# A change to a kernel

A Trainium2 kernel in raw Bass. Each change is traced through the code before it is run; then its result is given, and at the end why.

## The inputs

From the reference program:

~~~python
kernel_name = 'mk_audio_tower_d2_tok_audfeat1024_r4_a8d014'
~~~

The reference program's inputs, by name, type and shape:

~~~text
x: float32 [64, 32, 125]
L0_tok_W: float32 [256, 512]
L0_attn_W_qkv: float32 [256, 4096]
L0_attn_W_out: float32 [2048, 256]
L0_ffn_router_w: float32 [256, 8]
L0_ffn_w1: float32 [8, 256, 704]
L0_ffn_v1: float32 [8, 256, 704]
L0_ffn_w2: float32 [8, 704, 256]
L0_ffn_bias: float32 [256]
L1_attn_w_attn: float32 [256, 768]
L1_attn_b_attn: float32 [768]
L1_attn_la_attn: float32 [256, 16]
L1_attn_lb_attn: float32 [16, 768]
L1_attn_w_proj: float32 [256, 256]
L1_attn_b_proj: float32 [256]
L1_attn_la_proj: float32 [256, 16]
L1_attn_lb_proj: float32 [16, 256]
L1_attn_kv_scale: float32 []
L1_attn_kv_zero_point: float32 []
L1_ffn_W1: float32 [1024, 256]
L1_ffn_b1: float32 [1024]
L1_ffn_W2: float32 [256, 1024]
L1_ffn_b2: float32 [256]
~~~

## The kernel

This version passes the check below. Parts that the changes do not touch are left out, as marked.

~~~python
from contextlib import ExitStack
import concourse.bass as bass
from concourse import mybir
F32 = mybir.dt.float32
BF16 = mybir.dt.bfloat16
I32 = mybir.dt.int32
U32 = mybir.dt.uint32
ALU = mybir.AluOpType
ACT = mybir.ActivationFunctionType
AX = mybir.AxisListType
RMAX = bass.bass_isa.ReduceOp.max
P = 128
B, S, D = 64, 15, 256
T = B * S
NC = 2
TC = T // NC
GRP = 4 * S
NG = T // GRP
GC = NG // NC
GP = 64
NT = T // 120
DK = D // P
# ... lines 23 to 25 left out
NE, F = 8, 704
WE_COLS = DK * 2 * F + 6 * D
W2_AT = DK * 2 * F
EPS = 1e-5
MAGIC = 1.5 * 2.0 ** 23
TOPK = 2
NH1, HD1 = 16, 16
NU = NT // 2
# ... lines 34 to 40 stand in the diff
def build(nc, a, out):
    ctx = ExitStack()
    with ctx:
        def sb(name, shape, dt=F32):
            return ctx.enter_context(nc.sbuf_tensor(name, shape, dt))
        def sem(name):
            return ctx.enter_context(nc.semaphore(name))
        ps = ctx.enter_context(nc.psum_tensor("ps", [P, 8, 512], F32))
        h = sb("h", [P, DK, T])
        hn_flat = sb("hn", [P, DK * NG * GP])
        hn = hn_flat[:, :].rearrange("p (k g t) -> p k g t", k=DK, g=NG)
        hn_dense = hn_flat[:, 0:DK * T].rearrange("p (k t) -> p k t", k=DK)
        ident = sb("ident", [P, P])
        mean_w = sb("mean_w", [P, P])
        eps = sb("eps", [P, 1])
        rstd = sb("rstd", [TT, NC, 4])
        probe = sb("probe", [1, 12])
        experts = sb("experts", [P, NE, WE_COLS])
        arena = sb("arena", [P, 12352])
        def cut(n0, n):
            return arena[:, n0:n0 + n]
        QT_AT, KT_AT, PT_AT, V_AT, OT_AT, S_AT = 0, 1920, 2880, 3840, 5888, 7808
        MASK_AT, WQKV_AT, WOUT_AT = 9856, 10816, 11840
        xp = cut(0, 3840).rearrange("p (c k t) -> p c k t", c=NC, k=KT_TOK)
        w_tok = cut(S_AT, 1024).rearrange("p (k d) -> p k d", k=KT_TOK)
        pe_sb = sb("pe_sb", [P, DK, S])
        ln_xc = cut(V_AT, 1920).rearrange("p (c k t) -> p c k t", c=NC, k=DK)
        ln_sq = cut(V_AT + 1920, 1920).rearrange("p (c k t) -> p c k t", c=NC, k=DK)
        qT = cut(QT_AT, 1920).rearrange("p (g h q) -> p g h q", g=NG, h=2)
        kB = cut(KT_AT, 960).rearrange("p (g r k) -> p g r k", g=GC, r=2)
        pT = cut(PT_AT, 960).rearrange("p (g q) -> p g q", g=GC)
        vB = cut(V_AT, 2048).rearrange("p (g d) -> p g d", g=NG)
        oT = cut(OT_AT, 1920).rearrange("p (h t) -> p h t", h=2)
        sc = cut(S_AT, 2048).rearrange("p (c g r k) -> p c g r k", c=NC, g=GC, r=2)
        mask0 = cut(MASK_AT, 960).rearrange("p (n r k) -> p n r k", n=NPAIR, r=2)
        w_qkv = cut(WQKV_AT, 1024).rearrange("p (k n) -> p k n", k=DK)
        w_out = cut(WOUT_AT, 512).rearrange("p (h n) -> p h n", h=2)
        stat0 = sb("stat0", [P, NC, 3, GC * 2])
        hs = nc.dram_tensor("hs", (T, D), F32, kind="Internal").ap()
        ys = nc.dram_tensor("ys", (TOPK * T + NSLOT * P, D), F32, kind="Internal").ap()
        hn_rows = cut(0, 2048).rearrange("p (t d) -> p t d", t=NT)
        x_in_sb = cut(2048, 512).rearrange("p (b d) -> p b d", b=2)
        x_T = cut(2560, 512).rearrange("p (b k s) -> p b k s", b=2, k=DK)
        hid = cut(3072, 2 * F).rearrange("p (b f) -> p b f", b=2)
        hid_T = cut(4480, 1536).rearrange("p (b f s) -> p b f s", b=2, f=6)
        y_sb = cut(6016, 512).rearrange("p (b d) -> p b d", b=2)
# ... lines 87 to 92 stand in the diff
        prob = small(8, 64).rearrange("p (t e) -> p t e", t=NT)
        norm = small(72, 16).rearrange("p (n t) -> p n t", n=2)
        rank = small(88, 64).rearrange("p (t e) -> p t e", t=NT)
        chosen = small(152, 72).rearrange("p (t e) -> p t e", e=NE)
        pick = small(224, 128).rearrange("p (n t e) -> p n t e", n=TOPK, t=NT)
        n_tiles = small(352, 8)
        ends_by = small(360, 64).rearrange("p (e j) -> p e j", e=NE)
        ends = small(424, 8)
        begins = small(432, 8)
# ... lines 102 to 129 stand in the diff
        w_proj = cut(0, 512).rearrange("p (k n) -> p k n", k=DK)
        lora_att_a, lora_att_b = arena[0:LORA, 512:768], arena[0:LORA, 768:1536]
        lora_proj_a, lora_proj_b = arena[0:LORA, 1536:1792], arena[0:LORA, 1792:2048]
        small1 = cut(12160, 80)
        b_qk, b_proj, b_up, b_down = small1[:, 0:4], small1[:, 4:6], small1[:, 6:14], small1[:, 14:16]
        kv_scale, kv_zero, parity, mask1 = small1[:, 16:17], small1[:, 17:18], small1[:, 18:20], small1[:, 20:80]
        wide = experts[:, :, :].rearrange("p e n -> p (e n)")
# ... lines 137 to 143 left out
        sc1_parts = [lay(18048, 4096), cut(6528, 4096)]
        sc1 = [part.rearrange("p (b j a r k) -> p b j a r k", b=2, j=4, a=4, r=2) for part in sc1_parts]
        sc1_rows = [part.rearrange("p (b n k) -> p b n k", b=2, k=GP) for part in sc1_parts]
# ... lines 147 to 152 left out
        stat1 = cut(3840, 384).rearrange("p (u s n) -> p u s n", u=NU, s=3)
# ... lines 154 to 164 left out
        wqkv_in, wout_in, expert_in = sem("wqkv_in"), sem("wout_in"), sem("expert_in")
# ... lines 166 to 180 left out
        route_step, route_exp, count_done = sem("route_step"), sem("route_exp"), sem("count_done")
        places_set, hot_set = sem("places_set"), sem("hot_set")
        turned_to_slots, rows_in_set, rows_out_set, experts_set = (
            sem("turned_to_slots"), sem("rows_in_set"), sem("rows_out_set"), sem("experts_set"))
        x_loaded, y_stored = ([sem(f"{name}{b}") for b in range(2)] for name in ("x_loaded", "y_stored"))
        x_turned, x_copied = sem("x_turned"), sem("x_copied")
# ... lines 187 to 192 stand in the diff
        late_zeroed = sem("late_zeroed")
        proj1_done, qk1_copied, k1_step, k1_set = (
            sem("proj1_done"), sem("qk1_copied"), sem("k1_step"), sem("k1_set"))
        v1_done, v1_biased, v1_step, v1_copied = sem("v1_done"), sem("v1_biased"), sem("v1_step"), sem("v1_copied")
        inv_set = sem("inv_set")
        s1_done, s1_masked, s1_max, s1_less = sem("s1_done"), sem("s1_masked"), sem("s1_max"), sem("s1_less")
# ... lines 199 to 211 left out
        def bank(b, n=TC):
            return ps[:, b, 0:n]
        def ln_pe(pe, l, c, wait_h):
            wait_h(pe, c)
            for k in range(DK):
                mm = pe.matmul(bank(4 + c), mean_w[:, :], h[:, k, c * TC:(c + 1) * TC],
                               start=(k == 0), stop=(k == DK - 1))
            mm.then_inc(ln_mean, 1)
        def ln_pe_var(pe, l, c):
            pe.wait_ge(ln_sq_set, 2 * l + c + 1)
            for t in range(4):
                for k in range(DK):
                    mm = pe.matmul(ps[0:TT, 6 + c, t:t + 1], ln_sq[:, c, k, t * TT:(t + 1) * TT], mean_w[:, 0:1],
                                   start=(k == 0), stop=(k == DK - 1))
            mm.then_inc(ln_var, 1)
        def keep_warm(pe, n, b=7):
            for _ in range(n):
                pe.matmul(bank(b, P), mean_w[:, :], mean_w[:, :], start=True, stop=True)
# ... lines 230 to 237 left out
        def ln_dve_center(dve, l, c, wait_h):
            wait_h(dve, c)
            dve.wait_ge(ln_mean, 2 * l + c + 1)
            dve.tensor_tensor(ln_xc[:, c, :, :], h[:, :, c * TC:(c + 1) * TC],
                              bank(4 + c).unsqueeze(1).broadcast_to([P, DK, TC]), ALU.subtract).then_inc(ln_xc_set, 1)
# ... lines 243 to 259 left out
        def ln_act_sqrt(act, l, c):
            act.wait_ge(ln_var, 2 * l + c + 1)
            act.activation(rstd[:, c, :], ps[0:TT, 6 + c, 0:4], ACT.Sqrt, bias=eps[0:TT, 0:1]).then_inc(ln_sd_set, 1)
# ... lines 263 to 278 left out
        def _(sp):
# ... lines 280 to 290 left out
            sp.dma_start(experts[:, 0, :], a["experts"][0]).then_inc(expert_in, 16)
# ... lines 292 to 298 left out
            sp.dma_start(experts[:, 1, :], a["experts"][1]).then_inc(expert_in, 16)
            with sp.Fori(2, NPAIR) as i:
# ... lines 301 to 304 left out
                sp.dma_start(experts[:, i, :], a["experts"][i]).then_inc(expert_in, 16)
            next_out_weights(NPAIR - 1)
            sp.wait_ge(wo_done, 4 * NPAIR)
            sp.dma_start(route_const, a["route_const"]).then_inc(route_const_in, 16)
# ... lines 309 to 311 left out
            sp.wait_ge(expert_in, 16 * NE)
            for b in range(2):
                sp.wait_ge(x_loaded[b], 16)
            sp.wait_ge(rows_stored, 16)
            sp.dma_start(w_att, a["w_att"]).then_inc(att1_in, 16)
            sp.dma_start(cut(0, 512), a["w_proj"]).then_inc(att1_in, 16)
# ... lines 318 to 324 stand in the diff
                    sp.dma_start(y_got[0:TT, n, 4 * c:4 * c + 4, :],
                                 ys[r0:r0 + TC, :].rearrange("(t p) d -> p t d", p=TT)).then_inc(got[c], 16)
            sp.wait_ge(down_done, NSLOT)
            sp.dma_start(b_v, a["b_v"]).then_inc(bv_in, 16)
            sp.dma_start(w_up, a["w_up"]).then_inc(ffn1_in, 16)
# ... lines 330 to 335 left out
        def _(pe):
            pe.wait_ge(ones_set, 3)
            keep_warm(pe, 12)
            for c in range(NC):
                if c == 1:
                    pe.wait_ge(x_late_in, 16)
                for k in range(KT_TOK):
                    if c == 0 and k % 2 == 0:
                        pe.wait_ge(tok_in[k // 2], 32)
                    for m in range(DK):
                        mm = pe.matmul(bank(2 * c + m), w_tok[:, k, m * P:(m + 1) * P], xp[:, c, k, :],
# ... lines 347 to 356 left out
            def project_qk(i, c, first, banks):
# ... lines 358 to 456 left out
            for c in range(NC):
                pe.wait_ge(hn_set, 2 + c + 1)
                for t in range(4 * c, 4 * c + 4):
                    for k in range(DK):
                        mm = pe.matmul(ps[0:TT, 4, t * NE:(t + 1) * NE], hn_dense[:, k, t * TT:(t + 1) * TT],
                                       router[:, k, :], start=(k == 0), stop=(k == DK - 1))
                mm.then_inc(logits_done, 1)
            for t in range(NT):
                for k in range(DK):
                    mm = pe.transpose(ps[0:TT, t // 2, (t % 2) * D + k * P:(t % 2) * D + (k + 1) * P],
# ... lines 467 to 470 left out
            pos = ps[0:TT, 5, 0:(NT + 1) * NE].rearrange("p (t e) -> p t e", e=NE)
            pe.matmul(pos, ones[:, :], chosen[:, NT, :].unsqueeze(1).broadcast_to([TT, NT + 1, NE]),
                      start=True, stop=False, skip_group_check=True)
            for t in range(NT):
                pe.matmul(pos[:, t + 1:NT + 1, :], ones[:, :],
                          chosen[:, t, :].unsqueeze(1).broadcast_to([TT, NT - t, NE]),
# ... lines 477 to 480 left out
            for i in range(TOPK * NT):
                if i % NT == 0:
                    pe.wait_ge(hot_set, i // NT + 1)
                mm = pe.matmul(ps[:, 6, 0:2 * NSLOT], row_hot[0:TT, i, :],
                               tile_hot[0:TT, i, :, :].rearrange("p w s -> p (w s)"),
                               start=(i == 0), stop=(i == TOPK * NT - 1))
            mm.then_inc(turned_to_slots, 1)
            keep_warm(pe, 18)
            def turn_rows(u, b):
                pe.wait_ge(x_loaded[b], 16 * u + 16)
                for k in range(DK):
# ... lines 492 to 505 stand in the diff
                    pe.wait_ge(hidT_a, t)
                    pe.wait_ge(hidT_b, t)
                for f in range(6):
                    n = min(P, F - f * P)
                    mm = pe.transpose(ps[0:n, 4 + f // 4, (f % 4) * P:(f % 4 + 1) * P],
                                      hid[:, b, f * P:f * P + n], ident[:, :])
                    if f in (3, 5):
                        mm.then_inc(hid_turned, 1)
            def down(t, b, first=False):
                e = expert_at(t)
                pe.wait_ge(hidT_a, t + 1)
                pe.wait_ge(hidT_b, t + 1)
                if first:
# ... lines 519 to 528 stand in the diff
                e = expert_at(t)
                pe.wait_ge(x_copied, t + 1)
                if at > 0:
                    pe.wait_ge(gelu_done, 2 * t)
                up(t, b, e, (0, 1))
                if at > 0:
                    turn_hidden(t - 1, 1 - b, at == 1)
                up(t, b, e, (2, 3))
                if at != 3:
                    turn_rows(u + b, 1 - b)
# ... lines 539 to 554 stand in the diff
                    pe.matmul(ps[:, 2 * k + n, 0:384], lora_att_a[:, k * P:(k + 1) * P],
                              lora_att_b[:, n * 384:(n + 1) * 384], start=True, stop=True)
                mm = pe.matmul(bank(4 + k, D), lora_proj_a[:, k * P:(k + 1) * P], lora_proj_b, start=True, stop=True)
            mm.then_inc(lora_done, 1)
            keep_warm(pe, 16)
            pe.wait_ge(lora_added, 1)
            for t in range(NT):
# ... lines 562 to 564 left out
                for m in range(DK):
                    mm = pe.transpose(ps[:, 2 * (t // 4) + m, (t % 4) * TT:(t % 4 + 1) * TT],
# ... lines 567 to 575 left out
            def project_qk1(c):
                pe.wait_ge(hn_set, 4 + c + 1)
                for n in range(4):
                    if c == 1 and n >= 2:
                        pe.wait_ge(qk1_copied, 4 + n - 1)
                    for k in range(DK):
                        mm = pe.matmul(bank(n if c == 0 else 5 + 2 * (n % 2)), w_att[:, k, n * P:(n + 1) * P],
                                       hn[:, k, c * GC:(c + 1) * GC, 0:GRP], start=(k == 0), stop=(k == DK - 1))
                    mm.then_inc(proj1_done, 1)
            def values1(c):
                pe.wait_ge(hn_set, 4 + c + 1)
                for t in range(4 * c, 4 * c + 4):
                    if c == 1 and t % 2 == 0:
                        pe.wait_ge(v1_biased, t // 2 - 1)
                    for k in range(DK):
                        mm = pe.matmul(ps[:, 4 + 2 * (t // 2 % 2), (t % 2) * D:(t % 2 + 1) * D],
                                       hn[:, k, 2 * t:2 * t + 2, :], w_att[:, k, 2 * D:3 * D],
# ... lines 593 to 595 left out
            def scores1(u):
# ... lines 597 to 602 left out
                for n in range(8):
                    al, f, half = n // 4, n // 2 % 2, n % 2
                    g = 4 * u + 2 * al + half
                    for j in range(4):
                        at = (al * 2 + f) * 2 * GRP
# ... lines 608 to 690 left out
        def _(act):
# ... lines 692 to 715 left out
            def copy_probs(n, first=False):
                for b in range(2):
# ... lines 718 to 720 left out
                    act.activation(pT[:, 4 * b:4 * b + 4, :], bank(4 + b), ACT.Copy).then_inc(pt_copied, 1)
# ... lines 722 to 724 left out
            def copy_values(i, first):
# ... lines 726 to 730 left out
                for half in range(2):
                    for r in range(2):
                        ins = act.activation(
                            vB[64 * r:64 * r + 64, half:8:2, 64 * r:64 * r + 64],
                            ps[64 * half:64 * half + 64, 1, 0:512].rearrange("p (t r d) -> p t r d", t=4, r=2)[:, :, r, :],
                            ACT.Copy)
                ins.then_inc(v_copied[0], 1)
            def copy_out(n, c):
                for b in range(2):
                    act.wait_ge(pv_done, 2 * n + b + 1)
                    t0 = c * TC + b * 4 * GRP
                    act.activation(oT[:, :, t0:t0 + 4 * GRP].rearrange("p h (g q) -> p g h q", g=4),
                                   bank(6 + b).rearrange("p (g h q) -> p g h q", g=4, h=2),
                                   ACT.Copy).then_inc(ot_copied, 1)
# ... lines 745 to 760 left out
            with act.Fori(1, NPAIR) as i:
# ... lines 762 to 770 left out
            act.wait_ge(route_step, LOGITS_LESS)
            act.activation(prob, prob, ACT.Exp).then_inc(route_exp, 1)
            load_table(act, ACT.Gelu)
            for n in range(NT // 2):
                act.wait_ge(rows_turned, n + 1)
                act.activation(hn_rows[0:TT, 2 * n:2 * n + 2, :], ps[0:TT, n, :], ACT.Copy).then_inc(rows_copied, 1)
# ... lines 777 to 802 stand in the diff
            for c in range(NC):
                ln_act_sqrt(act, 2, c)
            def copy_qk1(c):
                for n in range(4):
                    act.wait_ge(proj1_done, 4 * c + n + 1)
                    src = bank(n if c == 0 else 5 + 2 * (n % 2)).rearrange("p (g t) -> p g t", g=GC)
# ... lines 809 to 814 left out
            def part_keys1(c):
                act.wait_ge(k1_step, 4 * c + 4)
                for r in range(2):
                    i = act.activation(k1[:, r, :, c * TC:(c + 1) * TC], kq[:, c, :, :], ACT.Copy,
                                       scale=parity[:, r:r + 1])
                i.then_inc(k1_set, 1)
            def copy_values1(c):
                act.wait_ge(v1_step, 4 * c + 4)
                act.wait_ge(lay_zeroed, 3)
                for half in range(2):
                    for r in range(2):
                        i = act.activation(
                            v1B[64 * r:64 * r + 64, GC * c + half:GC * (c + 1):2, :, HD1 * r:HD1 * (r + 1)],
                            v1[64 * half:64 * half + 64, 4 * c:4 * c + 4, :]
                            .rearrange("p t (n r d) -> p t n r d", r=2, d=HD1)[:, :, :, r, :], ACT.Copy)
                i.then_inc(v1_copied, 1)
            def exps1(u):
                act.wait_ge(*less1(u))
                part = sc1_rows[u // 2][:, u % 2, :, 0:GRP]
                act.activation(part, part, ACT.Exp).then_inc(exp1_done, 1)
            def copy_probs1(u):
                for n in range(4):
                    act.wait_ge(t1_done, 4 * u + n + 1)
                    act.activation(pT1[:, u % 2, n // 2, 4 * (n % 2):4 * (n % 2) + 4, :], ps[:, 4 + n % 2, :],
                                   ACT.Copy).then_inc(pt1_copied, 1)
            def copy_out1(u):
                act.wait_ge(pv1_done, u + 1)
                act.activation(oT1[:, :, u * 4 * GRP:(u + 1) * 4 * GRP], bank(6 + u % 2), ACT.Copy).then_inc(ot1_copied, 1)
# ... lines 843 to 863 left out
            for w, (wide_w, wide_q) in enumerate(((w_up, w_up_q), (w_down, w_down_q))):
                act.wait_ge(w_rounded, w + 1)
                act.activation(wide_q.rearrange("p k n -> p (k n)"), wide_w, ACT.Copy, bias=-MAGIC).then_inc(w_q_set, 1)
# ... lines 867 to 880 left out
            for m in range(HM):
                act.wait_ge(hid_rounded, m + 1)
                act.activation(hid_q[:, m, :], hid1[:, m, :], ACT.Copy, bias=-MAGIC).then_inc(hid_q_set, 1)
        @block.vector
        def _(dve):
            dve.memset(mean_w[:, :], 1.0 / D).then_inc(ones_set, 1)
            dve.memset(eps[:, :], EPS).then_inc(ones_set, 1)
            dve.memset(hn[:, :, :, GRP:GP], 0.0).then_inc(hn_zeroed, 1)
            dve.wait_ge(pe_in, 16)
            for c in range(NC):
                for m in range(DK):
                    dve.wait_ge(tok_done, 2 * c + m + 1)
                    dve.tensor_tensor(h[:, m, c * TC:(c + 1) * TC].rearrange("p (b s) -> p b s", s=S),
                                      bank(2 * c + m).rearrange("p (b s) -> p b s", s=S),
                                      pe_sb[:, m, :].unsqueeze(1).broadcast_to([P, TC // S, S]),
                                      ALU.add).then_inc(h_added, 1)
# ... lines 897 to 905 left out
            def mask_and_max(i, c, first):
# ... lines 907 to 912 left out
                for b in range(2):
                    dve.wait_ge(s_done, 2 * n + b + 1)
                    dve.tensor_tensor(
                        sc[0:120, c, 4 * b:4 * b + 4, :, 0:GRP],
                        ps[0:120, 2 + b, 0:TC].rearrange("p (g r k) -> p g r k", g=4, r=2),
                        mask0[0:120, i, :, :].unsqueeze(1).broadcast_to([120, 4, 2, GRP]), ALU.add).then_inc(s_masked, 1)
# ... lines 919 to 922 left out
            def sums(i, c):
                n = 2 * i + c
                dve.wait_ge(exp_done, n + 1)
                dve.tensor_reduce(stat0[0:120, c, 1, :], rows(c), AX.X, ALU.add).then_inc(sum_done, 1)
# ... lines 927 to 940 left out
            def add_out(i, c, last=False):
                n = 2 * i + c
                for m in range(DK):
                    dve.wait_ge(wo_done, 2 * n + m + 1)
                    part = h[:, m, c * TC:(c + 1) * TC]
                    dve.tensor_tensor(part, bank(m if last else 4 + m), part, ALU.add).then_inc(h_added, 1)
# ... lines 947 to 961 left out
            with dve.Fori(1, NPAIR) as i:
# ... lines 963 to 971 left out
            def step(ins):
                nonlocal steps
                steps += 1
                ins.then_inc(route_step, 1)
                dve.wait_ge(route_step, steps)
            def over(x, axis, shape):
                return x.unsqueeze(axis).broadcast_to(shape)
            dve.wait_ge(logits_done, NC)
            logits = ps[0:TT, 4, 0:NT * NE].rearrange("p (t e) -> p t e", t=NT)
            dve.wait_ge(route_const_in, 32)
            step(dve.tensor_reduce(top, logits, AX.X, ALU.max))
            step(dve.tensor_tensor(prob, logits, over(top, 2, [TT, NT, NE]), ALU.subtract))
            assert steps == LOGITS_LESS
            dve.wait_ge(route_exp, 1)
            step(dve.tensor_reduce(norm[:, 0, :], prob, AX.X, ALU.add))
            step(dve.reciprocal(norm[:, 1, :], norm[:, 0, :]))
            step(dve.tensor_tensor(prob, prob, over(norm[:, 1, :], 2, [TT, NT, NE]), ALU.mult))
            cube = [TT, NT, NE, NE]
            step(dve.tensor_tensor(cmp_a[0:TT], over(prob, 2, cube), over(prob, 3, cube), ALU.is_equal))
            step(dve.tensor_tensor(cmp_a[0:TT], cmp_a[0:TT], over(lower, 1, cube), ALU.mult))
            step(dve.tensor_tensor(cmp_b[0:TT], over(prob, 2, cube), over(prob, 3, cube), ALU.is_gt))
            step(dve.tensor_tensor(cmp_a[0:TT], cmp_a[0:TT], cmp_b[0:TT], ALU.add))
            step(dve.tensor_reduce(rank, cmp_a[0:TT], AX.X, ALU.add))
            step(dve.memset(chosen[:, NT, :], 0.0))
            step(dve.tensor_scalar(chosen[:, 0:NT, :], rank, float(TOPK), None, ALU.is_lt))
            assert steps == CHOSEN
            for n in range(TOPK):
# ... lines 999 to 1010 stand in the diff
            step(dve.tensor_reduce(slots_f, picked[:, 0], AX.X, ALU.add))
            step(dve.tensor_scalar(slot_tile, slots_f, (P - 1) / 2, 1.0 / P, ALU.subtract, ALU.mult))
            step(dve.tensor_scalar(slot_tile, slot_tile, MAGIC, MAGIC, ALU.add, ALU.subtract))
            dve.scalar_tensor_tensor(slot_row, slot_tile, -float(P), slots_f, ALU.mult, ALU.add).then_inc(places_set, 1)
            step(dve.tensor_tensor(picked[:, 1], pick, over(prob, 1, [TT, TOPK, NT, NE]), ALU.mult))
            step(dve.tensor_reduce(gates, picked[:, 1], AX.X, ALU.add))
            hot = [TT, TOPK * NT, NSLOT]
            step(dve.tensor_tensor(tile_hot[0:TT, :, 0, :], over(slot_tile, 2, hot), over(tile_no, 1, hot), ALU.is_equal))
            step(dve.tensor_tensor(tile_hot[0:TT, :, 1, :], tile_hot[0:TT, :, 0, :], over(gates, 2, hot), ALU.mult))
            step(dve.tensor_tensor(tile_hot[0:TT, :, 0, :], tile_hot[0:TT, :, 0, :], over(choice_no, 2, hot), ALU.mult))
            dve.wait_ge(places_set, 1)
# ... lines 1022 to 1028 stand in the diff
            number = ps[:, 6, 0:NSLOT]
            work = slot_work[:, 0, :]
            step(dve.tensor_scalar(work, number, T + 0.5, -float(T), ALU.is_gt, ALU.mult))
            step(dve.scalar_tensor_tensor(work, number, -1.0, work, ALU.add, ALU.add))
            dve.tensor_scalar(row_in[:, :], work, 0.0, None, ALU.max).then_inc(rows_in_set, 1)
            empty = slot_work[:, 1, :]
            step(dve.tensor_scalar(empty, number, 0.0, None, ALU.is_equal))
            step(dve.tensor_tensor(empty, empty, dump_row, ALU.mult))
            dve.tensor_copy(slot_gate[:, :], ps[:, 6, NSLOT:2 * NSLOT])
            dve.scalar_tensor_tensor(row_out[:, :], number, -1.0, empty, ALU.add, ALU.add).then_inc(rows_out_set, 1)
            def add_moe(c):
                dve.wait_ge(y_turned, 4 * c + 4)
                for m in range(DK):
                    part = h[:, m, c * TC:(c + 1) * TC]
                    dve.scalar_tensor_tensor(part, bank(2 * c + m), moe_bias[:, m:m + 1], part,
                                             ALU.add, ALU.add).then_inc(h_moe, 1)
            def gate_values(t, b):
                for j in range(2):
                    dve.wait_ge(gelu_done, 2 * t + j + 1)
                    dve.wait_ge(up_done, 4 * t + j + 3)
                    part = hid[:, b, j * FH:(j + 1) * FH]
                    dve.tensor_tensor(part, bank(2 + j, FH), part, ALU.mult).then_inc(hid_set, 1)
            def copy_turned(t, b):
                dve.wait_ge(hid_turned, 2 * t + 2)
                dve.tensor_copy(hid_T[:, b, 4, :], ps[:, 5, 0:P])
                dve.tensor_copy(hid_T[0:F - 5 * P, b, 5, :], ps[0:F - 5 * P, 5, P:2 * P]).then_inc(hidT_b, 1)
            def copy_y(u, b, first=False):
                dve.wait_ge(down_done, 2 * u + b + 1)
                if not first:
# ... lines 1058 to 1076 stand in the diff
                    part = w_att[:, k, n * 384:(n + 1) * 384]
                    dve.scalar_tensor_tensor(part, ps[:, 2 * k + n, 0:384], LORA_SCALE, part, ALU.mult, ALU.add)
# ... lines 1079 to 1087 stand in the diff
                dve.wait_ge(got[t // 4], 16 * TOPK)
                row = y_got[0:TT, 0, t, :]
                dve.tensor_tensor(row, row, y_got[0:TT, 1, t, :], ALU.add).then_inc(y_mixed, 1)
                if t % 4 == 3:
                    add_moe(t // 4)
            for c in range(NC):
# ... lines 1094 to 1100 left out
            def to_levels(x, steps, n):
                for s1, s2, op0, op1 in ((inv_scale, kv_zero, ALU.mult, ALU.add), (0.0, 255.0, ALU.max, ALU.min),
                                         (MAGIC, MAGIC, ALU.add, ALU.subtract),
                                         (kv_zero, kv_scale, ALU.subtract, ALU.mult)):
# ... lines 1105 to 1107 left out
            def bias_values1(c):
                for n in range(2):
                    dve.wait_ge(v1_done, 2 * c + n + 1)
                    dve.tensor_tensor(v1[:, 4 * c + 2 * n:4 * c + 2 * n + 2, :],
                                      ps[:, 4 + 2 * n, :].rearrange("p (t n) -> p t n", t=2),
                                      b_v.unsqueeze(1).broadcast_to([P, 2, D]), ALU.add).then_inc(v1_biased, 1)
# ... lines 1114 to 1140 left out
            def sums1(u):
                dve.wait_ge(exp1_done, u + 1)
                dve.tensor_reduce(stat1[:, u, 1, :], rows1(u), AX.X, ALU.add).then_inc(sum1_done, 1)
# ... lines 1144 to 1162 left out
            dve.tensor_tensor(rows1(NU - 1), rows1(NU - 1), stats1(NU - 1, 2), ALU.mult).then_inc(prob1_last, 1)
            dve.wait_ge(w_all, 1)
            dve.tensor_scalar(q_stat[:, 4:6], q_stat[:, 2:4], 1.0 / 127.0, 1e-8, ALU.mult, ALU.max).then_inc(w_step, 1)
# ... lines 1166 to 1168 left out
            for w, wide_w in enumerate((w_up, w_down)):
                dve.tensor_scalar(wide_w, wide_w, q_stat[:, 6 + w:7 + w], MAGIC, ALU.mult, ALU.add).then_inc(w_step, 1)
# ... lines 1171 to 1173 left out
            for c in range(NC):
                for m in range(DK):
                    dve.wait_ge(out1_done, 2 * c + m + 1)
                    part = h[:, m, c * TC:(c + 1) * TC]
# ... lines 1178 to 1181 left out
            for c in range(NC):
# ... lines 1183 to 1185 left out
                part = hn_dense[:, :, c * TC:(c + 1) * TC]
                dve.tensor_reduce(q_stat[:, 12 + c:13 + c], part, AX.XY, ALU.max).then_inc(x_range, 1)
                dve.tensor_reduce(q_stat[:, 14 + c:15 + c], part, AX.XY, ALU.min, negate=True).then_inc(x_range, 1)
            def levels(at, all_reduced, step_sem, n):
# ... lines 1190 to 1210 left out
            dve.tensor_tensor(q_stat[:, 20:21], q_stat[:, 26:27], q_stat[:, 4:5], ALU.mult).then_inc(x_step, 1)
            for c in range(NC):
                part = x_m[:, :, c * TC:(c + 1) * TC]
                dve.tensor_scalar(part, hn_dense[:, :, c * TC:(c + 1) * TC], q_stat[:, 27:28], MAGIC,
                                  ALU.mult, ALU.add).then_inc(x_step, 1)
                dve.wait_ge(x_step, 10 + c)
                dve.tensor_scalar(part, part, q_stat[:, 29:30], q_stat[:, 30:31], ALU.max, ALU.min).then_inc(x_rounded, 1)
            for n in range(HM):
                c, m = n // 4, n % 4 * 2
                dve.wait_ge(hid1_set, 2 * n + 2)
                part = hid1[:, m:m + 2, c * TC:(c + 1) * TC]
# ... lines 1222 to 1228 left out
            dve.tensor_tensor(q_stat[:, 21:22], q_stat[:, 50:51], q_stat[:, 5:6], ALU.mult).then_inc(hid_step, 1)
            for m in range(HM):
                row = hid1[:, m, :]
                dve.tensor_scalar(row, row, q_stat[:, 51:52], MAGIC, ALU.mult, ALU.add).then_inc(hid_step, 1)
# ... lines 1233 to 1248 left out
        def _(pool):
# ... lines 1250 to 1254 left out
            pool.memset(sc[:, :, :, :, GRP:GP], 0.0).then_inc(blocks_zeroed, 1)
            def normalise(i, c):
                n = 2 * i + c
                pool.wait_ge(rec_done, n + 1)
                part = sc[0:120, c, :, :, 0:GRP].rearrange("p g r k -> p (g r) k")
                pool.tensor_tensor(part, part, stat0[0:120, c, 2, :].unsqueeze(2).broadcast_to([120, 2 * GC, GRP]),
                                   ALU.mult).then_inc(prob_set, 1)
# ... lines 1262 to 1264 left out
            def load_rows(t):
                pool.indirect_dma_start(
                    out=x_in_sb[:, t % 2, :], out_offset=None, in_=hs,
                    in_offset=bass.IndirectOffsetOnAxis(ap=row_in[:, t:t + 1], axis=0)).then_inc(x_loaded[t % 2], 16)
            def store_rows(t):
                pool.wait_ge(y_copied, t + 1)
                pool.indirect_dma_start(
                    out=ys, out_offset=bass.IndirectOffsetOnAxis(ap=row_out[:, t:t + 1], axis=0),
                    in_=y_sb[:, t % 2, :], in_offset=None).then_inc(y_stored[t % 2], 16)
# ... lines 1274 to 1277 left out
            pool.wait_ge(rows_out_set, 1)
# ... lines 1279 to 1284 left out
            pool.wait_ge(down_done, NSLOT)
            pool.memset(q1[:, :, :, GRP:GP], 0.0).then_inc(lay_zeroed, 1)
            pool.memset(v1B, 0.0).then_inc(lay_zeroed, 1)
            pool.memset(sc1_rows[0][:, :, :, GRP:GP], 0.0).then_inc(lay_zeroed, 1)
# ... lines 1289 to 1291 left out
            pool.memset(sc1_rows[1][:, :, :, GRP:GP], 0.0).then_inc(late_zeroed, 1)
            def normalise1(u):
                pool.wait_ge(rec1_done, u + 1)
                part = sc1_rows[u // 2][:, u % 2, :, 0:GRP]
                pool.tensor_tensor(part, part, stat1[:, u, 2, :].unsqueeze(2).broadcast_to([P, 2 * NH1, GRP]),
                                   ALU.mult).then_inc(prob1_set, 1)
            def subtract_max1(u):
                pool.wait_ge(s1_max, u + 1)
                part = sc1_rows[u // 2][:, u % 2, :, 0:GRP]
# ... lines 1301 to 1307 left out
            for c in range(NC):
                pool.wait_ge(ln_xc_set, 2 * 3 + c + 1)
                for m in range(DK):
                    part = h[:, m, c * TC:(c + 1) * TC]
                    pool.tensor_scalar(part, part, b_down[:, m:m + 1], None, ALU.add).then_inc(h_biased, 1)
# ... lines 1313 to 1324 left out
def layer0_mask():
# ... lines 1326 to 1331 left out
    m = np.empty((2, GRP, 16, GRP), np.float32)
    for hq in range(2):
        for kv in range(16):
            m[hq, :, kv, :] = np.where(seen, slopes[2 * kv + hq] * rel, np.float32(-1e30))
    return m.reshape(120, 8, 2, GRP)
def layer1_masks():
    import numpy as np
    b, t = np.divmod(np.arange(GRP), S)
    seen = (b[:, None] == b[None, :]) & (t[:, None] >= t[None, :])
    m = np.zeros((2, GP, GRP), np.float32)
    m[:, 0:GRP, :] = np.where(seen, np.float32(0), np.float32(-1e30))
    odd = (np.arange(P) // HD1) % 2
    return np.concatenate([np.stack([1 - odd, odd], axis=1).astype(np.float32), m.reshape(P, GRP)], axis=1)
def kernel(**inputs):
# ... lines 1346 to 1351 left out
    idx = np.arange(S)[:, None] * 8 + np.arange(16)[None, :]
    feats = xp[:, :, idx].transpose(3, 1, 0, 2).reshape(KT_TOK, P, NC, TC)
    arrays = {
        "x_patches": feats.transpose(1, 2, 0, 3),
        "w_tok": v["L0_tok_W"].T.reshape(KT_TOK, P, D).transpose(1, 0, 2),
        "pos_enc": position_table().T.reshape(DK, P, S).transpose(1, 0, 2),
        "identity": np.eye(P, dtype=np.float32),
# ... lines 1359 to 1365 left out
    arrays["w_out"] = v["L0_attn_W_out"].reshape(NPAIR, 2, 2, HD0, D).transpose(0, 1, 3, 2, 4).reshape(NPAIR, P, 2, D)
    w1 = v["L0_ffn_w1"].reshape(NE, DK, P, F).transpose(0, 2, 1, 3)
    v1 = v["L0_ffn_v1"].reshape(NE, DK, P, F).transpose(0, 2, 1, 3)
    w2 = np.zeros((NE, 6 * P, D), np.float32)
    w2[:, 0:F] = v["L0_ffn_w2"]
    w2 = w2.reshape(NE, 6, P, D).transpose(0, 2, 1, 3)
    arrays["router"] = v["L0_ffn_router_w"].reshape(DK, P, NE).transpose(1, 0, 2)
# ... lines 1373 to 1379 stand in the diff
        np.tile(np.arange(P, dtype=np.float32), (TT, 1))], axis=1)
    arrays["dump_row"] = (1 + TOPK * T + P * np.arange(NSLOT)[None, :] + np.arange(P)[:, None]).astype(np.float32)
    arrays["w_att"] = v["L1_attn_w_attn"].reshape(DK, P, 3 * D).transpose(1, 0, 2)
    arrays["w_proj"] = v["L1_attn_w_proj"].reshape(DK, P, D).transpose(1, 0, 2).reshape(P, DK * D)
    arrays["lora"] = np.concatenate([v["L1_attn_la_attn"].T, v["L1_attn_lb_attn"], v["L1_attn_la_proj"].T,
                                     v["L1_attn_lb_proj"]], axis=1)
    arrays["small1"] = np.concatenate([
        v["L1_attn_b_attn"][0:2 * D].reshape(4, P).T, v["L1_attn_b_proj"].reshape(DK, P).T,
        v["L1_ffn_b1"].reshape(HM, P).T, v["L1_ffn_b2"].reshape(DK, P).T,
        np.broadcast_to(v["L1_attn_kv_scale"].reshape(1, 1), (P, 1)),
        np.broadcast_to(v["L1_attn_kv_zero_point"].reshape(1, 1), (P, 1)), layer1_masks()], axis=1)
    arrays["b_v"] = np.broadcast_to(v["L1_attn_b_attn"][2 * D:], (P, D))
    arrays["w_up"] = v["L1_ffn_W1"].T.reshape(DK, P, H1).transpose(1, 0, 2).reshape(P, DK * H1)
    arrays["w_down"] = v["L1_ffn_W2"].T.reshape(HM, P, D).transpose(1, 0, 2).reshape(P, HM * D)
    arrays["experts"] = np.concatenate([np.concatenate([w1, v1], axis=3).reshape(NE, P, DK * 2 * F),
                                        w2.reshape(NE, P, 6 * D)], axis=2)
# ... lines 1396 to 1401 left out
    out = nc.dram_tensor("out_dram", (P, DK, T), F32, kind="ExternalOutput").ap()
# ... lines 1403 to 1405 left out
    return got.transpose(2, 1, 0).reshape(B, S, D)
~~~

## The check

Each version is built for the chip and then run in the instruction-level simulator with its race detector on. The run must end, and the outputs must be finite and agree with the reference within bounds. A version can fail by a data race, a semaphore race, a deadlock, NaN or inf, wrong values, a read of memory that it has not written, or a refusal by the build. The simulator fills memory that was never written with NaN and refuses most reads of bytes that still belong to an earlier tile. The race detector takes semaphore waits and drains, with what follows from them, as order. Queue order serves between TensorE's matmuls and transposes, except in the row-tile case below; on another engine it does not order a compute instruction's write after an earlier compute instruction's read, whatever the distance. It also counts as data races, when nothing orders them, two engines on one PSUM bank and 32-partition quadrant, reads included; two matmuls from different row tiles of one tiling mode into one bank and quadrant; and two Pool instructions in which different Q7 cores both read or both write the same 16 partitions, the cores being counted from each operand's start partition. A wait on an engine's compute instruction covers its earlier compute instructions. Most reads of SBUF or PSUM bytes last written under another tensor's name are refused, padding included.

## Change 1, to the kernel above

~~~diff
--- before.py
+++ after.py
@@ -34,7 +34,9 @@
 LORA, LORA_SCALE = 16, 2.0
 H1 = 1024
 HM = H1 // P
-NSLOT = (TOPK * T) // P + NE - 1
+HALF = P // 2
+NHALF = (TOPK * T) // HALF + NE
+NSLOT = NHALF // 2
 FH = F // 2
 TT = 120
 LOGITS_LESS, CHOSEN = 2, 12
@@ -87,6 +89,8 @@
         y_got = cut(6528, 4096).rearrange("p (n t d) -> p n t d", n=TOPK, t=NT)
         cmp_a = cut(10624, 512).rearrange("p (t e j) -> p t e j", t=NT, e=NE)
         cmp_b = cut(11136, 512).rearrange("p (t e j) -> p t e j", t=NT, e=NE)
+        up_b = cut(6528, DK * 2 * F).rearrange("p (k n) -> p k n", k=DK)
+        down_b = hn_flat[:, 0:6 * D]
         def small(n0, n, rows=TT):
             return arena[0:rows, 6528 + n0:6528 + n0 + n]
         top = small(0, 8)
@@ -102,28 +106,29 @@
         slot = small(440, 64).rearrange("p (t e) -> p t e", t=NT)
         picked = small(504, 256).rearrange("p (w n t e) -> p w n t e", w=2, n=TOPK, t=NT)
         slots_f = small(760, 16)
-        ended = small(776, NSLOT * NE).rearrange("p (s e) -> p s e", e=NE)
-        expert_f = small(952, NSLOT)
-        slot_tile = small(976, 16)
-        slot_row = small(992, 16)
-        gates = small(1008, 16)
-        slot_work = cut(6528 + 1024, 2 * NSLOT).rearrange("p (n s) -> p n s", n=2)
+        ended = small(776, NHALF * NE).rearrange("p (s e) -> p s e", e=NE)
+        expert_f = small(1080, NHALF)
+        slot_tile = small(1120, 16)
+        slot_row = small(1136, 16)
+        gates = small(1152, 16)
+        slot_work = cut(6528 + 1168, 2 * NSLOT).rearrange("p (n s) -> p n s", n=2)
         row_hot = cut(2560, TOPK * NT * P).rearrange("p (i r) -> p i r", i=TOPK * NT)
         tile_hot = cut(4608, TOPK * NT * 2 * NSLOT).rearrange("p (i w s) -> p i w s", i=TOPK * NT, w=2)
         row_in = sb("row_in", [P, NSLOT], U32)
         row_out = sb("row_out", [P, NSLOT], U32)
         slot_gate = sb("slot_gate", [P, NSLOT])
-        expert_of = sb("expert_of", [1, NSLOT], I32)
+        expert_of = sb("expert_of", [1, NHALF], I32)
         router = sb("router", [P, DK, NE])
-        ROUTE_COLS = TT + 2 * NE * NE + NSLOT + TOPK * NT + P
+        ROUTE_COLS = TT + 2 * NE * NE + NHALF + TOPK * NT + P
         route_const = cut(7808, ROUTE_COLS)[0:TT]
         dump_row = cut(7808 + ROUTE_COLS, NSLOT)
         before = route_const[:, 0:TT]
         lower = route_const[:, TT:TT + 64].rearrange("p (e j) -> p e j", e=NE)
         upto = route_const[:, TT + 64:TT + 128].rearrange("p (e j) -> p e j", e=NE)
-        tile_no = route_const[:, TT + 128:TT + 128 + NSLOT]
-        choice_no = route_const[:, TT + 128 + NSLOT:TT + 128 + NSLOT + 16]
-        row_no = route_const[:, TT + 128 + NSLOT + 16:ROUTE_COLS]
+        half_no = route_const[:, TT + 128:TT + 128 + NHALF]
+        tile_no = half_no[:, 0:NSLOT]
+        choice_no = route_const[:, TT + 128 + NHALF:TT + 128 + NHALF + 16]
+        row_no = route_const[:, TT + 128 + NHALF + 16:ROUTE_COLS]
         ones = sb("ones", [TT, TT])
         moe_bias = sb("moe_bias", [P, DK])
         w_att = cut(10624, 1536).rearrange("p (k n) -> p k n", k=DK)
@@ -187,6 +192,7 @@
         up_done, gelu_done, hid_set = sem("up_done"), sem("gelu_done"), sem("hid_set")
         hid_turned, hidT_a, hidT_b = sem("hid_turned"), sem("hidT_a"), sem("hidT_b")
         down_done, y_copied = sem("down_done"), sem("y_copied")
+        up_staged, down_staged = sem("up_staged"), sem("down_staged")
         got = [sem(f"got{c}") for c in range(NC)]
         att1_in, small1_in, bv_in, ffn1_in = sem("att1_in"), sem("small1_in"), sem("bv_in"), sem("ffn1_in")
         lora_done, lora_added, lay_zeroed = sem("lora_done"), sem("lora_added"), sem("lay_zeroed")
@@ -318,7 +324,7 @@
             sp.dma_start(arena[0:LORA, 512:2048], a["lora"]).then_inc(att1_in, 16)
             sp.dma_start(small1, a["small1"]).then_inc(small1_in, 16)
             for b in range(2):
-                sp.wait_ge(y_stored[b], 16 * (NSLOT // 2))
+                sp.wait_ge(y_stored[b], 16 * ((NSLOT + 1 - b) // 2))
             for c in range(NC):
                 for n in range(TOPK):
                     r0 = n * T + c * TC
@@ -492,14 +498,17 @@
                     mm = pe.transpose(ps[:, 7, k * P:(k + 1) * P], x_in_sb[:, b, k * P:(k + 1) * P], ident[:, :])
                 mm.then_inc(x_turned, 1)
             def up(t, b, e, banks):
+                pe.wait_ge(up_staged, 2 * t + banks[0] // 2 + 1)
                 for j in banks:
                     for k in range(DK):
-                        mm = pe.matmul(bank(j, FH), x_T[:, b, k, :],
-                                       experts[:, e, k * 2 * F + j * FH:k * 2 * F + (j + 1) * FH],
+                        pe.matmul(ps[0:HALF, j, 0:FH], x_T[:, b, k, 0:HALF],
+                                  experts[:, e, k * 2 * F + j * FH:k * 2 * F + (j + 1) * FH],
+                                  start=(k == 0), stop=(k == DK - 1))
+                        mm = pe.matmul(ps[HALF:P, j, 0:FH], x_T[:, b, k, HALF:P], up_b[:, k, j * FH:(j + 1) * FH],
                                        start=(k == 0), stop=(k == DK - 1))
                     mm.then_inc(up_done, 1)
             def expert_at(t):
-                return pe.value_load(expert_of[0:1, bass.ds(t, 1)], min_val=0, max_val=NE - 1)
+                return pe.value_load(expert_of[0:1, bass.ds(2 * t, 1)], min_val=0, max_val=NE - 1)
             def turn_hidden(t, b, first=False):
                 pe.wait_ge(hid_set, 2 * t + 2)
                 if not first:
@@ -519,10 +528,12 @@
                     pe.wait_ge(rows_out_set, 1)
                 else:
                     pe.wait_ge(y_copied, t)
+                pe.wait_ge(down_staged, t + 1)
                 for f in range(6):
-                    n = min(P, F - f * P)
-                    mm = pe.matmul(bank(6, D), hid_T[0:n, b, f, :],
-                                   experts[0:n, e, W2_AT + f * D:W2_AT + (f + 1) * D], start=(f == 0), stop=(f == 5))
+                    pe.matmul(ps[0:HALF, 6, 0:D], hid_T[:, b, f, 0:HALF],
+                              experts[:, e, W2_AT + f * D:W2_AT + (f + 1) * D], start=(f == 0), stop=(f == 5))
+                    mm = pe.matmul(ps[HALF:P, 6, 0:D], hid_T[:, b, f, HALF:P], down_b[:, f * D:(f + 1) * D],
+                                   start=(f == 0), stop=(f == 5))
                 mm.then_inc(down_done, 1)
             def expert_tile(u, b, at=2):
                 t = 2 * u + b
@@ -539,16 +550,16 @@
                 if at > 0:
                     down(t - 1, 1 - b, at == 1)
             pe.wait_ge(experts_set, 1)
+            pe.wait_ge(expert_in, 16 * NE)
             turn_rows(0, 0)
             expert_tile(0, 0, at=0)
             expert_tile(0, 1, at=1)
-            with pe.Fori(1, NSLOT // 2 - 1) as u:
+            with pe.Fori(1, NSLOT // 2) as u:
                 expert_tile(u, 0)
                 expert_tile(u, 1)
-            expert_tile(NSLOT // 2 - 1, 0)
-            expert_tile(NSLOT // 2 - 1, 1, at=3)
-            turn_hidden(NSLOT - 1, 1)
-            down(NSLOT - 1, 1)
+            expert_tile(NSLOT // 2, 0, at=3)
+            turn_hidden(NSLOT - 1, 0)
+            down(NSLOT - 1, 0)
             pe.wait_ge(att1_in, 48)
             for k in range(DK):
                 for n in range(2):
@@ -777,26 +788,34 @@
             def copy_x(t, b):
                 act.wait_ge(x_turned, t + 1)
                 act.activation(x_T[:, b, :, :], bank(7, D), ACT.Copy).then_inc(x_copied, 1)
+            def stage_down(t, at=2):
+                e = act.value_load(expert_of[0:1, bass.ds(2 * t + 1, 1)], min_val=0, max_val=NE - 1)
+                if at > 1:
+                    act.wait_ge(down_done, t)
+                act.activation(down_b, experts[:, e, W2_AT:W2_AT + 6 * D], ACT.Copy).then_inc(down_staged, 1)
             def expert_tile(t, b, at=2):
                 for j in range(2):
                     act.wait_ge(up_done, 4 * t + j + 1)
                     act.activation(hid[:, b, j * FH:(j + 1) * FH], bank(j, FH), ACT.Gelu).then_inc(gelu_done, 1)
                 if at > 0:
                     copy_hidden(t - 1, 1 - b)
+                    stage_down(t - 1, at)
                 if at != 3:
                     copy_x(t + 1, 1 - b)
             def copy_hidden(t, b):
                 act.wait_ge(hid_turned, 2 * t + 1)
                 act.activation(hid_T[:, b, 0:4, :], ps[:, 4, :], ACT.Copy).then_inc(hidT_a, 1)
+            act.wait_ge(experts_set, 1)
+            act.wait_ge(expert_in, 16 * NE)
             copy_x(0, 0)
             expert_tile(0, 0, at=0)
             expert_tile(1, 1, at=1)
-            with act.Fori(1, NSLOT // 2 - 1) as u:
+            with act.Fori(1, NSLOT // 2) as u:
                 expert_tile(2 * u, 0)
                 expert_tile(2 * u + 1, 1)
-            expert_tile(NSLOT - 2, 0)
-            expert_tile(NSLOT - 1, 1, at=3)
-            copy_hidden(NSLOT - 1, 1)
+            expert_tile(NSLOT - 1, 0, at=3)
+            copy_hidden(NSLOT - 1, 0)
+            stage_down(NSLOT - 1)
             load_table(act, ACT.Sqrt)
             for c in range(NC):
                 ln_act_square(act, 2, c)
@@ -999,12 +1018,12 @@
                 step(dve.tensor_scalar(pick[:, n, :, :], rank, float(n), None, ALU.is_equal))
             dve.wait_ge(count_done, 1)
             counts = ps[0:TT, 5, NT * NE:(NT + 1) * NE]
-            step(dve.tensor_scalar(n_tiles, counts, P / 2 - 0.5, 1.0 / P, ALU.add, ALU.mult))
+            step(dve.tensor_scalar(n_tiles, counts, HALF / 2 - 0.5, 1.0 / HALF, ALU.add, ALU.mult))
             step(dve.tensor_scalar(n_tiles, n_tiles, MAGIC, MAGIC, ALU.add, ALU.subtract))
             step(dve.tensor_tensor(ends_by, over(n_tiles, 1, [TT, NE, NE]), upto, ALU.mult))
             step(dve.tensor_reduce(ends, ends_by, AX.X, ALU.add))
             step(dve.tensor_tensor(begins, ends, n_tiles, ALU.subtract))
-            step(dve.scalar_tensor_tensor(slot, over(begins, 1, [TT, NT, NE]), float(P),
+            step(dve.scalar_tensor_tensor(slot, over(begins, 1, [TT, NT, NE]), float(HALF),
                                           ps[0:TT, 5, 0:NT * NE].rearrange("p (t e) -> p t e", t=NT),
                                           ALU.mult, ALU.add))
             step(dve.tensor_tensor(picked[:, 0], pick, over(slot, 1, [TT, TOPK, NT, NE]), ALU.mult))
@@ -1022,7 +1041,7 @@
             for n in range(TOPK):
                 dve.tensor_tensor(row_hot[0:TT, n * NT:(n + 1) * NT, :], over(slot_row[:, n * NT:(n + 1) * NT], 2, [TT, NT, P]),
                                   over(row_no, 1, [TT, NT, P]), ALU.is_equal).then_inc(hot_set, 1)
-            step(dve.tensor_tensor(ended, over(ends, 1, [TT, NSLOT, NE]), over(tile_no, 2, [TT, NSLOT, NE]), ALU.is_le))
+            step(dve.tensor_tensor(ended, over(ends, 1, [TT, NHALF, NE]), over(half_no, 2, [TT, NHALF, NE]), ALU.is_le))
             step(dve.tensor_reduce(expert_f, ended, AX.X, ALU.add))
             dve.tensor_scalar(expert_of[:, :], expert_f[0:1, :], NE - 1.0, None, ALU.min).then_inc(experts_set, 1)
             dve.wait_ge(turned_to_slots, 1)
@@ -1058,19 +1077,43 @@
                     dve.wait_ge(y_stored[b], 16 * u)
                 dve.tensor_scalar(y_sb[:, b, :], bank(6, D), slot_gate[:, bass.ds(2 * u + b, 1)], None, ALU.mult)\
                     .then_inc(y_copied, 1)
-            def expert_tile(u, b, first=False):
-                copy_turned(2 * u + b - 1, 1 - b)
-                gate_values(2 * u + b, b)
-                copy_y(u + b - 1, 1 - b, first)
-            gate_values(0, 0)
-            expert_tile(0, 1, first=True)
-            expert_tile(1, 0, first=True)
+            def stage_up(t, part, e, first=False):
+                if not first:
+                    dve.wait_ge(up_done, 4 * t - 2 + 2 * part)
+                dve.tensor_copy(up_b[:, :, part * F:(part + 1) * F],
+                                experts[:, e, 0:DK * 2 * F].rearrange("p (k n) -> p k n", k=DK)
+                                [:, :, part * F:(part + 1) * F]).then_inc(up_staged, 1)
+            def second_expert(t):
+                return dve.value_load(expert_of[0:1, bass.ds(2 * t + 1, 1)], min_val=0, max_val=NE - 1)
+            def expert_tile(u, b, at=2):
+                t = 2 * u + b
+                if at > 0:
+                    copy_turned(t - 1, 1 - b)
+                if at != 3:
+                    e = second_expert(t + 1)
+                    stage_up(t + 1, 0, e)
+                gate_values(t, b)
+                if at != 3:
+                    stage_up(t + 1, 1, e)
+                if at > 0:
+                    copy_y(u + b - 1, 1 - b, at == 1)
+            dve.wait_ge(experts_set, 1)
+            dve.wait_ge(rows_out_set, 1)
+            dve.wait_ge(expert_in, 16 * NE)
+            e = second_expert(0)
+            for part in range(2):
+                stage_up(0, part, e, first=True)
+            dve.memset(hid_T[HALF:P, :, 5, :], 0.0)
+            expert_tile(0, 0, at=0)
+            expert_tile(0, 1, at=1)
+            expert_tile(1, 0, at=1)
             expert_tile(1, 1)
             with dve.Fori(2, NSLOT // 2) as u:
                 expert_tile(u, 0)
                 expert_tile(u, 1)
-            copy_turned(NSLOT - 1, 1)
-            copy_y(NSLOT // 2 - 1, 1)
+            expert_tile(NSLOT // 2, 0, at=3)
+            copy_turned(NSLOT - 1, 0)
+            copy_y(NSLOT // 2, 0)
             dve.wait_ge(lora_done, 1)
             for k in range(DK):
                 for n in range(2):
@@ -1079,9 +1122,9 @@
                 i = dve.scalar_tensor_tensor(w_proj[:, k, :], bank(4 + k, D), LORA_SCALE, w_proj[:, k, :],
                                              ALU.mult, ALU.add)
             i.then_inc(lora_added, 1)
-            dve.memset(hn[:, :, :, GRP:GP], 0.0)
             dve.wait_ge(small1_in, 16)
             dve.wait_ge(down_done, NSLOT)
+            dve.memset(hn[:, :, :, GRP:GP], 0.0)
             dve.reciprocal(inv_scale, kv_scale).then_inc(inv_set, 1)
             dve.tensor_scalar(b_q, b_qk[:, 0:2], HD1 ** -0.5, None, ALU.mult).then_inc(inv_set, 1)
             for t in range(NT):
@@ -1373,7 +1416,7 @@
     arrays["moe_bias"] = v["L0_ffn_bias"].reshape(DK, P).T
     r8, r120 = np.arange(NE), np.arange(TT)
     row = np.concatenate([(r8[None, :] < r8[:, None]).ravel(), (r8[None, :] <= r8[:, None]).ravel(),
-                          np.arange(NSLOT)]).astype(np.float32)
+                          np.arange(NHALF)]).astype(np.float32)
     arrays["route_const"] = np.concatenate([
         (r120[:, None] < r120[None, :]).astype(np.float32), np.tile(row, (TT, 1)),
         (1 + TT * np.arange(TOPK * NT)[None, :] + r120[:, None]).astype(np.float32),
~~~

### Trace

1. Hunks in order.
 - Constants: HALF=64, NHALF=1920//64+8=38, NSLOT=19 (it was 15+8-1=22).
 - Views: `up_b` is arena 6528..9344; `down_b` is `hn_flat` 0..1536.
 - Routing scratch is enlarged or moved: `ended` grows in place, `expert_f`, `slot_tile`, `slot_row`, `gates`, `slot_work` move; `expert_of` has 38 entries; `half_no` is added to `route_const`.
 - Semaphores `up_staged`, `down_staged`.
 - SP: the `y_stored[b]` count.
 - PE: `up` and `down` are split by partition half in banks 0..3 and 6; odd tail.
 - ACT: `stage_down`, tail. DVE: divisors 64, `stage_up`, `hid_T` memset, loop, moved `hn` memset.
 - Host: `np.arange(NHALF)`.

2. Slot arithmetic. The worst number of half tiles is at most (1920+8*63)/64 = 37.9, so 37, and 38 suffice. Rounding (count+31.5)/64: 0 gives 0.49 to 0, 1 gives 0.508 to 1, 64 gives 1.49 to 1, 65 gives 1.508 to 2. `slot` uses `float(HALF)`; `slot_tile` still splits by 128, so half s belongs to tile s//2, and halves 2t and 2t+1 are the rows 0..63 and 64..127. `expert_of` counts ends at or below the half number. Consistent.

3. Scratch layout. `ended` 776+304=1080; `expert_f` to 1118; `slot_tile` 1120, `slot_row` 1136, `gates` 1152..1168; `slot_work` to 1206, so arena 7734, below `route_const` at 7808. ROUTE_COLS = 120+128+38+16+128 = 430, and `dump_row` is 8238..8257. `tile_hot` is 4608+608=5216. The host row has 64+64+38 in the same order as the slices. No overlap.

4. Does `up_b` (6528..9344) clobber live data? Under it lie the routing scratch, `route_const` and `dump_row`. PE reads `chosen` and constants there before `turned_to_slots`, which DVE has waited on. DVE's own reads need more than queue order: `dve.wait_ge(experts_set, 1)` and `dve.wait_ge(rows_out_set, 1)` come before the first `stage_up`, and the latter is on the last routing instruction, so it covers all earlier ones. `w_att` starts at 10624, clear of it. All is under the name arena.

5. `y_got` also starts at 6528. SP waits `y_stored[0]` ≥ 16*10 and `y_stored[1]` ≥ 16*9: tiles 0,2..18 are ten, 1..17 nine. The store of tile 18 follows `y_copied` 19, hence `down_done` 19, hence every `up` on PE and the last `stage_up`. Ordered.

6. `stage_up` against PE. For t=1, part 0 waits `up_done` ≥ 2, part 1 ≥ 4; for t=18, 70 and 72. Each tile adds four, so part 0 waits for banks 0,1 of tile t-1, which read columns 0..704: exactly what part 0 overwrites. PE waits `up_staged` ≥ 2t+1 for banks (0,1), 2t+2 for (2,3); two increments per tile. Matching.

7. `stage_down`. Tile 0 has no wait, but `copy_hidden` before it waited `hid_turned` 1, and PE issued its `hn_dense` logits and transposes before that in queue order. Tile 1 comes with at=2 from act tile 2 and waits `down_done` ≥ 1; tile 17 waits 17; tile 18, by default at=2, waits 18. PE's `down(t)` waits `down_staged` t+1. The single buffer is safe.

8. Does the new chain deadlock? Trip t in the middle. PE: up(0,1), turn_hidden(t-1), up(2,3), turn_rows(t+1), down(t-1). ACT: gelu(t), copy_hidden(t-1), stage_down(t-1) needing `down_done` t-1 (made in PE trip t-1), copy_x(t+1). DVE: copy_turned(t-1), stage_up(t+1,0) needing 4t+2, gate_values(t), stage_up(t+1,1) needing 4t+4, copy_y(t-1). PE's up(t) needs stages made in DVE trip t-1, whose waits are met by up(t-1). down(t-1) needs `y_copied` t-1, given by copy_y(t-2) in DVE trip t-1. No cycle. At the start all experts must arrive: SP's loads wait only on attention events.

9. Odd tail. PE's Fori(1, 9) runs tiles 2..17, then `expert_tile(NSLOT // 2, 0, at=3)` is tile 18. ACT is the same. DVE unrolls 0..3, its Fori(2, 9) runs 4..17, then 18. In tile 17, PE calls turn_rows(9,0), waiting `x_loaded[0]` 160, ten loads. copy_y(9,0) waits `y_stored[0]` 144, nine stores, tiles 0..16. The index 2*18+1=37 is inside 38. Pool's calling loops are left out; `t % 2` indexes a Python list, so they unroll over integers, and whether they cover 19 tiles is not shown.

10. Half matmuls. Outputs `ps[0:HALF, ...]` and `ps[HALF:P, ...]` start at 0 and 64, K=128 for both, so the same row span and different column tiles. The Trainium skill's PSUM page says a `first_mm` clears bits only in the quadrants written and that groups in different quadrants of a bank are independent, so interleaved starts do no harm. The group check is not shown. N is 352 or 256, within a bank.

11. `down` with f=5 now reads all 128 partitions of `hid_T`. `copy_turned` writes 0..63 (704-640=64). `dve.memset(hid_T[HALF:P, :, 5, :], 0.0)` fills the others, after `turned_to_slots` freed `tile_hot` at 5120..5216; PE sees it through `hidT_b`, a later DVE increment. The expert rows there are zero from `np.zeros`, loaded for all partitions.

12. PSUM reuse. Banks 0,1 wait `gelu_done`; banks 2,3 follow the `hid_set` wait in `turn_hidden`; bank 6 `y_copied`. The LoRA matmuls follow `hid_set` 38 and `hidT_a`/`hidT_b` 19. Both readers are clear.

13. `experts` has new readers, ACT and DVE. Pool's zeroing and SP's later loads wait `down_done` 19, which implies `down_staged` 19 and all `stage_up`. The moved `hn` memset now follows `down_done` too, so it cannot strike `down_b`; it still precedes the layer-1 centering on DVE. `value_load` on ACT and DVE comes after `experts_set`; shapes [P,2,704] and [P,1536] agree, fp32 in SBUF.

14. Weighing: no fault was found. The riskiest access is the first `stage_up` over routing scratch, closed by the `rows_out_set` wait on DVE. Remaining doubt lies in unseen Pool loops and in the group check on interleaved halves. The forecast is a pass.

Verdict before the run: it passes the check (chance of passing: 80 in 100).

### Result

The version passed the check. It also gave the right result on a Trainium2 chip.

## Why change 1 passed

A near version failed with a data race:

~~~text
RaceCondition: Single-core race (core 0)
WRITE(arena) without proper synchronization with prior op READ(arena) which is DVE instruction #225, but this WRITE is only synchronized with DVE instructions through #223.
Prior Instruction I-2969 : DVE TensorScalarPtr out=[dt.uint32@row_out_set:[[19, 128], [1, 19]]] in=[dt.float32@ps_set+3072:[[4096, 128], [1, 19]], -1, dt.float32@arena_set+7715:[[12352, 128], [1, 19]]] op0=AluOpType.add reverse0=False op1=AluOpType.add reverse1=False apply_transpose=False is_tensor_scalar_addr=False is_scalar_tensor_tensor=True is_tensor_tensor_scan=False negate_second_output=False  update:S[rows_out_set]++1
[cut]
~~~

From that version to this one:

~~~diff
--- before.py
+++ after.py
@@ -1099,4 +1099,5 @@
                     copy_y(u + b - 1, 1 - b, at == 1)
             dve.wait_ge(experts_set, 1)
+            dve.wait_ge(rows_out_set, 1)
             dve.wait_ge(expert_in, 16 * NE)
             e = second_expert(0)
~~~

The riskiest place is the reuse of routing scratch by the expert staging. `up_b` covers arena columns 6528 to 9344. `slot_work` lies inside it at 7696 to 7734, and its second row, `empty`, starts at 6528 + 1168 + 19 = 7715.

The last routing instruction, `dve.scalar_tensor_tensor(row_out[:, :], number, -1.0, empty, ...)`, reads that row and increments `rows_out_set`. It is not inside `step`, so no DVE wait follows it there. The passing version adds `dve.wait_ge(rows_out_set, 1)` before the first `stage_up`.

The near version lacks only that line. Its message names the prior reader: input `arena_set+7715`, update `S[rows_out_set]++1`, instruction #225, with the write ordered only through #223. The message does not name the writer. It is likely the first `stage_up(0, 1, e, first=True)`, whose k=0 run is columns 7232 to 7936. The `experts_set` wait cannot help, because that increment is issued before #225.

The deciding rule comes from the stated check and is confirmed by the message: queue order on DVE does not order a write after an earlier read. The Trainium skill's Vector page measures stale same-engine reads after writes, not this case. The near version's effect on a chip is not run.

The trace in hindsight. Step 4 decided it: it named `dve.wait_ge(rows_out_set, 1)` as the guard and said DVE's own reads "need more than queue order", which is the near version's fault exactly. Step 8's "SP's loads wait only on attention events" rests partly on left-out lines, and step 9 left open whether Pool's loops cover 19 tiles. Step 10 left the group check on interleaved halves open. The pass settles all three for the build and simulator; the right result on the chip shows that the version works there too.

To carry over. When a change overlays a new buffer on scratch that the same Vector engine has just read, find the last reader of every overlapped byte and check that a semaphore incremented by it or by a later compute instruction of that engine is waited on, or that an explicit drain comes, before the first overwrite; a wait on an earlier instruction does not cover it.
